# A change to a kernel

A Trainium2 kernel in raw Bass. Each change is traced through the code before it is run; then its result is given, and at the end why.

## The kernel

This version passes the check below. Parts that the changes do not touch are left out, as marked.

~~~python
from contextlib import ExitStack
import concourse.bass as bass
import concourse.mybir as mybir
import numpy as np
F32 = mybir.dt.float32
F32R = mybir.dt.float32r
ALU = mybir.AluOpType
ACT = mybir.ActivationFunctionType
AX = mybir.AxisListType
P = 128
D = 512
NF = D // P
HEADS, HD = 16, 32
GROUPS = HEADS // 4
DFF = 2048
NM = DFF // P
TOK = 512
NB = TOK // P
SUP = 1024
CH = 32
NC = SUP // CH
NU = GROUPS * NC
TC = TOK // CH
TU = GROUPS * TC
K2, V2, Q2, P2, B2 = range(5)
# ... lines 26 to 32 stand in the diff
    j = (p % CH)[:, None]
# ... lines 34 to 42 stand in the diff
PROJ = [("b", 0)] + [(k, g4) for g4 in range(GROUPS) for k in ("v", "q", "k")]
PROJ_AT = {kg: j for j, kg in enumerate(PROJ)}
# ... lines 45 to 48 left out
def solver_slots(systems):
    slots = [[] for _ in range(2 * NC * systems)]
    turn = 1200
    for s in range(1, systems):
        steps = [("turn", n, turn) for n in range(GROUPS)]
        for j in range(1, CH - 1):
            w = 3 * (CH - 1 - j) * j + 64
            steps += [("mul", j, w), ("add", j, w)]
        steps += [("back", n, turn) for n in range(GROUPS)]
        begin, end = max(0, 2 * (NC * (s - 1) - 8)), 2 * (NC * s - 8)
        share = sum(w for _, _, w in steps) / (end - begin - 1)
        credit, at = 0, 0
        for half in range(begin, end):
# ... lines 62 to 71 stand in the diff
    NBLK = T // P
    x_v = a["L0_attn_x"].rearrange("a (t b p) d -> (a t) p b d", b=NB, p=P)
    out_v = out.rearrange("a (t b p) d -> (a t) p b d", b=NB, p=P)
    x1_v = x1_d.rearrange("(t b p) d -> t p b d", b=NB, p=P)
    z_v = z_d.rearrange("(t b p) d -> t p b d", b=NB, p=P)
# ... lines 77 to 87 left out
    def heads(b):
        return b.rearrange("p h j -> p (h j)")
    with ExitStack() as top:
        def sems(names):
            return [top.enter_context(nc.semaphore(n)) for n in names.split()]
        def sbuf(stack, name, shape, dt=F32):
            return stack.enter_context(nc.sbuf_tensor(name, shape, dt))
        bank = [top.enter_context(nc.psum_tensor(f"bank{i}", [P, 512], F32)) for i in range(8)]
        cst = sbuf(top, "cst", [P, C_END])
        win = sbuf(top, "win", [P, NF, P])
        wout = sbuf(top, "wout", [P, D])
        w1t = sbuf(top, "w1t", [P, 8])
        b1t = sbuf(top, "b1t", [P, 8])
        w2t = sbuf(top, "w2t", [P, 8])
        bint = sbuf(top, "bint", [P, 1])
        b2t = sbuf(top, "b2t", [P, 1])
        boutb = sbuf(top, "boutb", [P, D])
# ... lines 105 to 113 stand in the diff
        d_x, d_x1, (p_win, p_wout) = sems("d_x0 d_x1"), sems("d_s0 d_s1"), sems("p_win p_wout")
        d_stage = sems(" ".join(f"d_stage{i}" for i in range(8)))
        STAGED2 = 32
        STAGED3 = [48] * 4 + [16] * 4
        with ExitStack() as st:
            kb2 = [sbuf(st, f"kb{i}", [P, TC, GROUPS, CH]) for i in range(2)]
            vb = sbuf(st, "vb", [P, TC, GROUPS, CH])
            qk = sbuf(st, "qk", [P, 2, TC, GROUPS, CH])
            pb = sbuf(st, "pb", [P, TC, GROUPS, CH])
            rawk = sbuf(st, "rawk", [P, TC, GROUPS, CH])
            kbuf = sbuf(st, "kbuf", [P, TC, GROUPS, CH])
            ltb = sbuf(st, "ltb", [P, TC, GROUPS, CH])
            sq = sbuf(st, "sq", [P, TC, CH])
# ... lines 127 to 133 stand in the diff
            wbeta = rawk[:, 0:4, :, :].rearrange("p k g c -> p k (g c)")
            wp["b"] = sbuf(st, "wb_hi", [P, NF, P], F32R), sbuf(st, "wb_lo", [P, NF, P], F32R)
# ... lines 136 to 158 stand in the diff
        v_bn0, v_ag0, v_nm0, v_xb, v_g, v_x1, v_bn1, v_ag1, v_nm1, v_ri, v_h, v_lo = sems(
            "v_bn0 v_ag0 v_nm0 v_xb v_g v_x1 v_bn1 v_ag1 v_nm1 v_ri v_h v_lo")
        v_bs, v_V, v_K, v_nrm, v_rn, v_kn, v_KT, v_kbT, v_lt, v_P, v_wbc, v_wb, v_wlo = sems(
            "v_bs v_V v_K v_nrm v_rn v_kn v_KT v_kbT v_lt v_P v_wbc v_wb v_wlo")
        o_z, o_rs0, o_rs1, o_ri, o_bg, o_pow, o_kb = sems("o_z o_rs0 o_rs1 o_ri o_bg o_pow o_kb")
        def product(e, o, lhs, rhs, first, last):
# ... lines 165 to 167 left out
        def sp_project(e):
# ... lines 169 to 181 left out
            def store_v(t):
                e.wait_ge(v_V, 4 * t + 4)
                e.dma_start(slot(t, V2), chunked(vb[:, :, :, :])).then_inc(d_v, 16)
# ... lines 185 to 187 left out
            def store_k(t):
                e.wait_ge(v_kn, 4 * t + 4)
                e.dma_start(slot(t, K2), chunked(kb2[t % 2][:, :, :, :])).then_inc(d_k, 16)
# ... lines 191 to 193 left out
            def store_gram(t):
                e.wait_ge(v_lt, 16 * t + 16)
                e.dma_start(lt_d[t // 2, :, (t % 2) * TC:(t % 2 + 1) * TC, :, :], ltb[:, :, :, :]).then_inc(d_lts, 16)
                e.wait_ge(v_P, 16 * t + 16)
                e.dma_start(slot(t, P2), chunked(pb[:, :, :, :])).then_inc(d_p, 16)
            def load_weights(i):
                j = i % 8
# ... lines 201 to 206 stand in the diff
            e.dma_start(wbraw[:, :, :], a["L0_attn_wbeta"].rearrange("(k p) h -> p k h", p=P)).then_inc(d_w1, 16)
            for h in range(4):
                e.dma_start(bbeta[32 * h:32 * h + GROUPS, :],
# ... lines 210 to 217 left out
            for i in range(8, 12):
                load_weights(i)
# ... lines 220 to 230 stand in the diff
                store_q(t)
            store_k(NT - 1)
            store_b(NT - 1)
            store_gram(NT - 1)
        def pe_project(e):
# ... lines 236 to 255 left out
            def hidden(t):
                e.wait_ge(a_xT, 4 * t + 4)
                bank_free(WIN_BANK)
                for f in range(NF):
                    m = e.matmul(bank[WIN_BANK][:, :], win[:, f, :], xT1[:, f, :], start=f == 0, stop=f == NF - 1)
                m.then_inc(p_win, 1)
                released[WIN_BANK] = a_relu, 8 * t + 8
            def ffn_out(t):
                e.wait_ge(v_g, 8 * t + 8)
# ... lines 265 to 271 stand in the diff
                kind, g4 = PROJ[j]
                bk, c = (13 * t + j) % 3, slice(g4 * P, (g4 + 1) * P)
# ... lines 274 to 276 left out
                elif t == 0 and g4 == 0:
# ... lines 278 to 337 left out
        def act_project(e):
# ... lines 339 to 351 left out
                             scale=rs_x1[:, NB * t + b:NB * t + b + 1]).then_inc(a_y1, 1)
            def x_turned(t, f):
# ... lines 354 to 359 stand in the diff
                if f == 0:
                    if t:
# ... lines 362 to 364 left out
                e.activation(hT1[0][:, f, :], bank[H_BANK[f]][:, :], ACT.Copy,
                             scale=ln1[:, f:f + 1]).then_inc(a_hi, 1)
            def relus(t, *hs):
                for h in hs:
                    if h == 0:
                        e.wait_ge(p_win, t + 1)
# ... lines 371 to 418 left out
            def split(i):
                e.wait_ge(d_stage[i % 8], 16 * (i // 8 + 1))
                e.activation(pieces1[i][1], stage1[i % 8], ACT.Copy).then_inc(a_whi, 1)
# ... lines 422 to 511 left out
        def dve_project(e):
# ... lines 513 to 522 left out
            def shift0(t):
                e.wait_ge(o_rs0, 2 * t + 2)
                e.scalar_tensor_tensor(nm1[:, :], mv1[0][:, :, 0], -1.0, rs1[:, :],
                                       ALU.mult, ALU.mult).then_inc(v_nm0, 1)
            def add_bout(t, b):
                i = t % 2
                e.wait_ge(a_y0, 4 * t + b + 1)
                if t == 0 and b == 0:
# ... lines 531 to 547 stand in the diff
                    e.wait_ge(p_wout, 4 * t + b + 1)
                    e.wait_ge(v_xb, 4 * t + b + 1)
                    e.tensor_tensor(X[t % 2][:, b, :], bank[6 + b % 2][:, :], X[t % 2][:, b, :],
                                    ALU.add).then_inc(v_x1, 1)
# ... lines 552 to 561 left out
            def shift1(t):
                u = slice(NB * t, NB * t + NB)
                e.wait_ge(o_rs1, 2 * t + 2)
                e.scalar_tensor_tensor(nm_x1[:, u], mv1[1][:, :, 0], -1.0, rs_x1[:, u],
                                       ALU.mult, ALU.mult).then_inc(v_nm1, 1)
                e.tensor_tensor(ri[:, :], rs_x1[:, u], rs_x1[:, u], ALU.mult).then_inc(v_ri, 1)
                e.wait_ge(v_ri, 3 * t + 1)
                e.tensor_tensor(ri[:, :], ri[:, :], mv1[1][:, :, 1], ALU.mult).then_inc(v_ri, 1)
                e.wait_ge(v_ri, 3 * t + 2)
                e.tensor_scalar(ri[:, :], ri[:, :], RMS_EPS, None, ALU.add).then_inc(v_ri, 1)
            def scale_h(t, b):
# ... lines 573 to 575 left out
                e.tensor_scalar(Y[t % 2][:, b, :], Y[t % 2][:, b, :], ri[:, b:b + 1], None,
                                ALU.mult).then_inc(v_h, 1)
            def h_low(t, f):
                e.wait_ge(a_hi, 4 * t + f + 1)
                e.scalar_tensor_tensor(hT1[1][:, f, :], bank[H_BANK[f]][:, :], ln1[:, f:f + 1], hT1[0][:, f, :],
                                       ALU.mult, ALU.subtract).then_inc(v_lo, 1)
            def turn_beta(t):
# ... lines 583 to 585 left out
                e.transpose(flat(bs[:, :, :]), proj[(13 * t) % 2][:, :]).then_inc(v_bs, 1)
            def turn_v(t, g4):
# ... lines 588 to 591 left out
                e.transpose(vb[:, :, g4, :], blocks(proj[n % 2][:, :])).then_inc(v_V, 1)
# ... lines 593 to 598 left out
            def norms(t, g4):
                e.wait_ge(a_sq, 4 * t + g4 + 1)
                e.tensor_reduce(nrm[:, g4 * TC:(g4 + 1) * TC], sq[:, :, :], AX.X, ALU.add).then_inc(v_nrm, 1)
            def scale_k(t, g4):
                u, n = slice(g4 * TC, (g4 + 1) * TC), 4 * t + g4
                K = kb2[t % 2][:, :, g4, :]
# ... lines 605 to 613 stand in the diff
                e.transpose(qk[:, 1, :, g4, :], K).then_inc(v_KT, 1)
            def turn_kb(t, g4):
                e.wait_ge(o_kb, 4 * t + g4 + 1)
                e.transpose(rawk[:, :, g4, :], kbuf[:, :, g4, :]).then_inc(v_kbT, 1)
            def mask(t, n):
                g4, c = n // 4, slice(4 * (n % 4), 4 * (n % 4) + 4)
                gb = bank[6 + n % 2][:, 0:4 * WIDE].rearrange("p (u s i) -> p u s i", s=2, i=CH)
                e.wait_ge(p_gram, 16 * t + n + 1)
                if t:
                    e.wait_ge(d_lts, 16 * t)
                    e.wait_ge(d_p, 16 * t)
                e.tensor_tensor(ltb[:, c, g4, :], gb[:, :, 1, :], gmask[:, 0:1, :].broadcast_to([P, 4, CH]),
# ... lines 626 to 631 stand in the diff
            e.wait_ge(d_par, PAR)
            e.scalar_tensor_tensor(b1t[:, :], w1t[:, :], bint[:, 0:1], b1t[:, :],
                                   ALU.mult, ALU.add).then_inc(v_fold, 1)
# ... lines 635 to 642 left out
            for h in range(4):
                e.tensor_copy(wbeta[:, :, 32 * h:32 * h + GROUPS], wbraw[:, :, h:HEADS:4]).then_inc(v_wbc, 1)
            e.wait_ge(a_wb, 1)
            e.tensor_tensor(wp["b"][1][:, :, :], wbeta, wp["b"][0][:, :, :], ALU.subtract).then_inc(v_wb, 1)
# ... lines 647 to 682 left out
            for t in range(NT):
# ... lines 684 to 704 left out
                if t + 2 < NT:
                    shift0(t + 2)
# ... lines 707 to 712 stand in the diff
                    mask(t - 1, 5)
                turn_v(t, 1)
# ... lines 715 to 781 left out
        def pool_project(e):
# ... lines 783 to 789 left out
            def deviation1(t):
                u = slice(NB * t, NB * t + NB)
                e.wait_ge(v_ag1, t + 1)
                e.tensor_scalar(rs_x1[:, u], mv1[1][:, :, 1], LN_EPS, None, ALU.add).then_inc(o_rs1, 1)
# ... lines 794 to 798 left out
            def betas(t):
# ... lines 800 to 802 left out
                e.tensor_copy(bg1[t % 2][:, :, :], bs[:, :, 0:GROUPS]).then_inc(o_bg, 1)
            def root(t, g4):
                e.wait_ge(v_nrm, 4 * t + g4 + 1)
                u = slice(g4 * TC, (g4 + 1) * TC)
                e.tensor_tensor(nrm[:, u], nrm[:, u], pos_half.broadcast_to([P, TC]), ALU.pow).then_inc(o_pow, 1)
            def beta_k(t, g4):
                e.wait_ge(v_kn, 4 * t + g4 + 1)
# ... lines 810 to 812 left out
                    e.wait_ge(v_kbT, 4 * (t - 1) + g4 + 1)
                else:
# ... lines 815 to 820 stand in the diff
            deviation0(0)
            deviation1(0)
            inverse(0)
            deviation0(1)
            for t in range(NT):
                betas(t)
# ... lines 827 to 836 stand in the diff
                    deviation1(t + 1)
                root(t, 1)
# ... lines 839 to 845 stand in the diff
        with ExitStack() as st:
            wo = sbuf(st, "wo_hi", [P, NF, D], F32R), sbuf(st, "wo_lo", [P, NF, D], F32R)
            bo = sbuf(st, "bo", [P, D])
            ringA = sbuf(st, "ringA", [P, 4, 3, P])
            ringB = sbuf(st, "ringB", [P, 4, 3, P])
            lt = sbuf(st, "lt", [P, NC, GROUPS, CH])
            xt = [sbuf(st, f"xt{i}", [P, NC, GROUPS, CH]) for i in range(2)]
            sysf = sbuf(st, "sysf", [P, GROUPS, CH * (CH + 1)])
            tmp = sbuf(st, "tmp", [P, GROUPS, 16 * 15])
            nR = [sbuf(st, f"nR{i}", [P, GROUPS, CH]) for i in range(2)]
            de = [sbuf(st, f"de{i}", [P, GROUPS, HD]) for i in range(2)]
            sT = [sbuf(st, f"sT{i}", [P, GROUPS, HD]) for i in range(2)]
            oh = sbuf(st, "oT_hi", [P, GROUPS, P], F32R), sbuf(st, "oT_lo", [P, GROUPS, P], F32R)
            x1b = [sbuf(st, f"x1b{i}", [P, D]) for i in range(2)]
            zb = [sbuf(st, f"zb{i}", [P, D]) for i in range(2)]
        stage2 = [b[:, :] for b in x1b + zb]
        RK, RV, RX = range(3)
        RQ, RP, RB = range(3)
        sysb = sysf[:, :, 0:CH * CH].rearrange("p n (i j) -> p n i j", i=CH)
        diagonal = sysf[:, :, :].rearrange("p n (i x) -> p n i x", x=CH + 1)[:, :, :, 0]
        SLOTS = solver_slots(NS)
        SOLVES = 2 * (CH - 2)
        B_WO, B_R, B_DELTA, B_STATE, B_OUT = 0, (1, 3), (4, 5), 6, (7, 2)
        d_bo, d_lt = sems("d_bo d_lt")
# ... lines 870 to 878 stand in the diff
        def pair_bank(q):
# ... lines 880 to 896 stand in the diff
                e.dma_start(ringB[:, c % 4, :, :], heads_d[c, :, Q2:B2 + 1, :]).then_inc(d_B[c % 4], 16)
            def load_x1(blk):
                i = blk % 2
# ... lines 900 to 931 stand in the diff
                    load_x1(blk + 1)
# ... lines 933 to 943 stand in the diff
            def tiles(out, lhsT, rhs, first):
                for n in range(GROUPS):
                    for h in range(4):
                        r = slice(32 * h, 32 * h + 32)
                        m = e.matmul(out[r, n, :], lhsT[r, n, :], rhs[r, n, :], start=first and n == 0, stop=True,
                                     skip_group_check=True)
                return m
            def split(b):
                return b.rearrange("p (n d) -> p n d", n=GROUPS)
            def place(j):
# ... lines 954 to 956 left out
            def values(j):
                tiles(place(j), split(ringA[:, j, RX, :]), split(ringA[:, j, RV, :]), j % 2 == 0)
            def keys(j):
                tiles(split(bank[B_R[j % 2]][:, 0:P]), split(ringA[:, j, RK, :]), split(ringA[:, j, RX, :]),
                      True).then_inc(p_R, 1)
            def ahead(j):
                values(j)
                keys(j)
            def delta(j):
# ... lines 966 to 973 stand in the diff
                for k in ks:
                    f, (x, y) = k // 3, ((0, 0), (0, 1), (1, 0))[k % 3]
                    m = e.matmul(bank[B_WO][:, :], oh[x][:, f, :], wo[y][:, f, :], start=k == 0, stop=k == 11)
# ... lines 977 to 1019 stand in the diff
                        e.reg_add(now, now, 1)
                        delta(j)
                        if j == 0:
                            e.wait_ge(d_B[0], slot_b)
                            e.wait_ge(v_olo, out)
                            e.reg_add(out, out, 4)
                        out_state(j)
                        if j == 0:
                            e.wait_ge(d_A[2], slot_a)
                            e.wait_ge(d_A[3], slot_a)
# ... lines 1030 to 1035 left out
                        elif j == 3:
                            e.wait_ge(d_A[0], next_a)
                            e.wait_ge(d_A[1], next_a)
                            e.reg_add(next_a, next_a, 32)
                            ahead(0)
                        e.wait_ge(a_delta, now)
                        if j < 3:
                            e.wait_ge(d_B[j + 1], slot_b)
# ... lines 1044 to 1050 left out
                        elif j == 1:
                            e.wait_ge(v_olo, out)
                            e.wait_ge(v_z, out)
                            e.reg_add(out, out, 4)
                            out_product(range(0, 4))
                        elif j == 2:
# ... lines 1057 to 1098 stand in the diff
                             ACT.Copy).then_inc(a_delta, 2)
            def state(c):
                e.wait_ge(p_state, c + 1)
# ... lines 1102 to 1109 stand in the diff
                e.wait_ge(d_x1b[i], 16 * (blk // 2 + 1))
                if blk >= 2:
# ... lines 1112 to 1132 stand in the diff
            normalize(NBLK - 1)
        def dve_delta(e):
            def turn(s, n):
                if n == 0:
                    e.wait_ge(d_lt, 16 * (s + 1))
                if s:
                    e.wait_ge(v_back, 4 * (s - 1) + n + 1)
                e.transpose(sysb[:, n, :, :], lt[:, :, n, :].rearrange("p c i -> p i c")).then_inc(v_turn, 1)
            def back(s, n):
                e.wait_ge(v_sol, SOLVES * (s + 1))
                if n == 0:
# ... lines 1144 to 1151 stand in the diff
                tt = tmp[:, 0:3, 0:rows * j].rearrange("p n (i k) -> p n i k", i=rows)
                if kind == "mul":
                    if j == 1:
                        e.wait_ge(v_turn, 4 * s + 4)
                    else:
                        e.wait_ge(v_sol, n)
                    e.tensor_tensor(tt, N[:, :, j + 1:CH, j:j + 1].broadcast_to([P, 3, rows, j]),
                                    N[:, :, j:j + 1, 0:j].broadcast_to([P, 3, rows, j]), ALU.mult).then_inc(v_sol, 1)
                else:
                    e.wait_ge(v_sol, n + 1)
                    e.tensor_tensor(N[:, :, j + 1:CH, 0:j], N[:, :, j + 1:CH, 0:j], tt, ALU.add).then_inc(v_sol, 1)
            def solver(c, half):
                for s, kind, j in SLOTS[2 * c + half]:
                    if kind == "turn":
                        turn(s, j)
                    elif kind == "back":
                        back(s, j)
                    else:
                        solve(s, kind, j)
            def low(q):
                e.wait_ge(a_ohi, q + 1)
# ... lines 1173 to 1193 stand in the diff
                    low(2 * blk - 1)
                if at == 3:
# ... lines 1196 to 1202 left out
        def pool_delta(e):
            def solve(s, kind, j):
                rows, n = CH - 1 - j, (SOLVES + 1) * s + 2 * j - 1
                N = sysb[:, 3, :, :]
                tt = tmp[:, 3, 0:rows * j].rearrange("p (i k) -> p i k", i=rows)
                if kind == "mul":
                    if j == 1:
                        e.wait_ge(v_turn, 4 * s + 4)
                        e.memset(diagonal, 1.0).then_inc(o_sol, 1)
                    else:
                        e.wait_ge(o_sol, n)
                    e.tensor_tensor(tt, N[:, j + 1:CH, j:j + 1].broadcast_to([P, rows, j]),
                                    N[:, j:j + 1, 0:j].broadcast_to([P, rows, j]), ALU.mult).then_inc(o_sol, 1)
                else:
                    e.wait_ge(o_sol, n + 1)
                    e.tensor_tensor(N[:, j + 1:CH, 0:j], N[:, j + 1:CH, 0:j], tt, ALU.add).then_inc(o_sol, 1)
# ... lines 1219 to 1222 left out
            def add_bo(blk):
                i = blk % 2
                e.wait_ge(a_y2, blk + 1)
                if blk == 0:
                    e.wait_ge(d_bo, 16)
# ... lines 1228 to 1236 stand in the diff
                    add_bo(blk - 1)
                solver(c, 0)
                solver(c, 1)
            add_bo(NBLK - 1)
# ... lines 1241 to 1397 left out
        def act_dense(e):
# ... lines 1399 to 1449 left out
            def split(i):
                e.wait_ge(d_stage[i % 8], STAGED3[i % 8] + 16 * (i // 8 + 1))
                e.activation(pieces3[i][1], stage3[i % 8], ACT.Copy).then_inc(a_whi3, 1)
# ... lines 1453 to 1489 left out
        def dve_dense(e):
# ... lines 1491 to 1541 left out
            def split(i):
                e.wait_ge(a_whi3, i + 1)
                e.tensor_tensor(pieces3[i][2], stage3[i % 8], pieces3[i][1], ALU.subtract).then_inc(v_wlo3, 1)
# ... lines 1545 to 1586 left out
        def pool_dense(e):
# ... lines 1588 to 1590 left out
            def add_x1(t, b):
# ... lines 1592 to 1599 left out
                e.tensor_tensor(z[:, b, :], z[:, b, :], b2b[:, :], ALU.add).then_inc(o_sb, 1)
            def deviation(t):
# ... lines 1602 to 1604 left out
                e.tensor_scalar(rs3[:, :], mv3[:, :, 1], LN_EPS, None, ALU.add).then_inc(o_rs3, 1)
                e.wait_ge(o_rs3, 2 * t + 1)
                e.tensor_tensor(rs3[:, :], rs3[:, :], neg_half, ALU.pow).then_inc(o_rs3, 1)
            def add_bout(t, b):
                e.wait_ge(a_y3, 4 * t + b + 1)
                e.tensor_tensor(Z[t % 2][:, b, :], Z[t % 2][:, b, :], boutb[:, :], ALU.add).then_inc(o_xb3, 1)
# ... lines 1611 to 1624 left out
        block = top.enter_context(nc.Block())
        @block.sync
# ... lines 1627 to 1632 stand in the diff
                e.wait_ge(s, 16 * (NT // 2))
            e.drain().then_inc(done1, 1)
            sp_delta(e)
            e.wait_ge(done2, 4)
            for s in d_z:
                e.wait_ge(s, 16 * (NBLK // 2))
# ... lines 1639 to 1641 left out
        def _(e):
            act_project(e)
            e.drain().then_inc(done1, 1)
# ... lines 1645 to 1648 left out
        def _(e):
            dve_project(e)
            e.drain().then_inc(done1, 1)
# ... lines 1652 to 1655 left out
        def _(e):
            pool_project(e)
            e.drain().then_inc(done1, 1)
# ... lines 1659 to 1662 left out
        def _(e):
            pe_project(e)
            e.drain().then_inc(done1, 1)
# ... lines 1666 to 1672 left out
def kernel(**inputs):
# ... lines 1674 to 1679 left out
    arrays, args = {}, {}
    for name in _INS:
        v = _np.ascontiguousarray(inputs[name])
        arrays[f"in_{name}"] = v
        args[name] = nc.dram_tensor(f"in_{name}", v.shape, _mybir.dt.from_np(v.dtype), kind="ExternalInput").ap()
    arrays["consts"] = shape_constants()
    consts = nc.dram_tensor("consts", arrays["consts"].shape, f32, kind="ExternalInput").ap()
    shape = inputs['L0_attn_x'].shape
    T = shape[1]
    out = nc.dram_tensor("out", shape, f32, kind="ExternalOutput").ap()
    x1_d = nc.dram_tensor("x1_scratch", (T, D), f32).ap()
# ... lines 1691 to 1696 stand in the diff
~~~

## The check

Each version is built for the chip and then run in the instruction-level simulator with its race detector on. The run must end, and the outputs must be finite and agree with the reference within bounds. A version can fail by a data race, a semaphore race, a deadlock, NaN or inf, wrong values, a read of memory that it has not written, or a refusal by the build. The simulator fills memory that was never written with NaN and refuses most reads of bytes that still belong to an earlier tile.

## Change 1, to the kernel above

~~~diff
--- before.py
+++ after.py
@@ -26,7 +26,7 @@
 WIDE = 2 * CH
 LN_EPS, RMS_EPS, NORM_EPS = 1e-5, 1e-6, 1e-6
 SHORT = {"allow_slow_non_contiguous": True}
-C_ID, C_GM, C_BD, C_EYE, C_POW, C_END = 0, 128, 192, 196, 228, 244
+C_ID, C_GM, C_POW, C_END = 0, 128, 192, 204
 def shape_constants():
     c = np.zeros((P, C_END), np.float32)
     p = np.arange(P)
@@ -34,9 +34,7 @@
     i = np.arange(CH)[None, :]
     c[:, C_ID:C_GM] = np.eye(P)
     c[:, C_GM:C_GM + 32] = -1.0 * (j < i)
-    c[:, C_GM + 32:C_BD] = j <= i
-    c[:, C_BD:C_EYE] = (p // 32)[:, None] == np.arange(4)
-    c[:, C_EYE:C_POW] = j == i
+    c[:, C_GM + 32:C_POW] = j <= i
     c[:, C_POW:C_POW + 8] = -0.5
     c[:, C_POW + 8:C_END] = 0.5
     return c
@@ -62,10 +60,10 @@
             credit += share
             while at < len(steps) and (credit > 0 or half == end - 1):
                 credit -= steps[at][2]
-                slots[half].append((s, *steps[at][:2]))
+                slots[half].append((s - 1, *steps[at][:2]))
                 at += 1
     return slots
-def macaron(nc, a, consts, out, x1_d, z_d, heads_d, lt_d):
+def macaron(nc, a, consts, out, x1_d, z_d, heads_d, lt_d, xt_d):
     T = a["L0_attn_x"].shape[1]
     NT, NS = T // TOK, T // SUP
     CHUNKS = NS * NC
@@ -105,9 +103,7 @@
         rs_x1 = sbuf(top, "rs_x1", [P, NBLK])
         nm_x1 = sbuf(top, "nm_x1", [P, NBLK])
         ident = cst[:, C_ID:C_GM]
-        gmask = cst[:, C_GM:C_BD].rearrange("p (s i) -> p s i", s=2)
-        bdmask = cst[:, C_BD:C_EYE]
-        eye = cst[:, C_EYE:C_POW]
+        gmask = cst[:, C_GM:C_POW].rearrange("p (s i) -> p s i", s=2)
         neg_half, pos_half = cst[:, C_POW:C_POW + 4], cst[:, C_POW + 8:C_POW + 9]
         d_par, o_zb2, a_half, v_fold, done1, done2 = sems("d_par o_zb2 a_half v_fold done1 done2")
         PAR = 16 * 15
@@ -127,7 +123,6 @@
             bs = sbuf(st, "bs", [P, TC, CH])
             bg1 = [sbuf(st, f"bg{i}", [P, TC, GROUPS]) for i in range(2)]
             nrm = sbuf(st, "nrm", [P, TU])
-            rn = sbuf(st, "rn", [P, TU])
             stage1 = [every(b[:, 4 * n:4 * n + 4, :, :]) for b in (kbuf, ltb) for n in range(4)]
             wp = {n: (sbuf(st, f"w{n}_hi", [P, NF, D], F32R), sbuf(st, f"w{n}_lo", [P, NF, D], F32R))
                   for n in KINDS}
@@ -136,23 +131,37 @@
             bias = {n: sbuf(st, f"b{n}", [P, GROUPS]) for n in KINDS}
             bbeta = sbuf(st, "bbeta", [P, 1])
             ln1 = sbuf(st, "ln1", [P, NF])
-            wbraw = sbuf(st, "wbraw", [P, NF, HEADS])
             X = [sbuf(st, f"X{i}", [P, NB, D]) for i in range(2)]
             Y = [sbuf(st, f"Y{i}", [P, NB, D]) for i in range(2)]
             xT1 = sbuf(st, "xT", [P, NF, TOK])
             hT1 = sbuf(st, "hT_hi", [P, NF, TOK], F32R), sbuf(st, "hT_lo", [P, NF, TOK], F32R)
             relu1 = [sbuf(st, f"relu{i}", [P, TOK]) for i in range(2)]
-            g1 = [sbuf(st, f"g{i}", [P, TOK]) for i in range(2)]
+            g1 = sbuf(st, "g1", [P, TOK])
             stats1 = [sbuf(st, f"stats{i}", [P, NB, 6]) for i in range(2)]
             mv1 = [sbuf(st, f"mv{i}", [P, NB, 2]) for i in range(2)]
             rs1 = sbuf(st, "rs", [P, NB])
             nm1 = sbuf(st, "nm", [P, NB])
             ri = sbuf(st, "ri", [P, NB])
+            sys0 = sbuf(st, "sys0", [P, CH * (CH + 1)])
+            tmp0 = sbuf(st, "tmp0", [P, 16 * 15])
             proj = [sbuf(st, f"proj{i}", [P, TOK]) for i in range(2)]
+            wbraw = proj[1][:, 0:NF * HEADS].rearrange("p (k h) -> p k h", h=HEADS)
         pieces1 = [(a[f"L0_attn_w{n}"][k * P:(k + 1) * P, :], wp[n][0][:, k, :], wp[n][1][:, k, :])
                    for n in KINDS for k in range(NF)]
         d_w1, d_k, d_v, d_q, d_b, d_p, d_lts = sems("d_w d_k d_v d_q d_b d_p d_lts")
         SMALL1 = 16 * 9
+        AT0, EACH0 = 3, 3
+        lt0 = xT1[:, 0:2, :].rearrange("p f x -> p (f x)").rearrange("p (c i) -> p c i", i=CH)
+        xt0 = xT1[:, 2:4, :].rearrange("p f x -> p (f x)").rearrange("p (c i) -> p c i", i=CH)
+        N0 = sys0[:, 0:CH * CH].rearrange("p (i j) -> p i j", i=CH)
+        diagonal0 = sys0[:, :].rearrange("p (i x) -> p i x", x=CH + 1)[:, :, 0]
+        SOLVES0 = 2 * (CH - 2)
+        d_lt0, d_xt0, v_turn0, v_back0, o_sol0 = sems("d_lt0 d_xt0 v_turn0 v_back0 o_sol0")
+        def group_in(t):
+            n, r = divmod(t - AT0, EACH0)
+            return n if r == 0 and 0 <= n < GROUPS else None
+        def group_out(t):
+            return group_in(t - EACH0)
         p_xt, p_ht, p_proj, p_gram = sems("p_xt p_ht p_proj p_gram")
         a_y0, a_y1, a_xT, a_hi, a_relu, a_ev, a_sq, a_whi, a_wb = sems(
             "a_y0 a_y1 a_xT a_hi a_relu a_ev a_sq a_whi a_wb")
@@ -201,6 +210,17 @@
                 if i >= 8:
                     e.wait_ge(v_wlo, i - 8 + 1)
                 e.dma_start(stage1[j], pieces1[i][0]).then_inc(d_stage[j], 16)
+            def load_system0(t):
+                n = group_in(t)
+                if n is not None:
+                    e.wait_ge(d_lts, 32)
+                    e.wait_ge(p_win, min(t + 2, NT))
+                    e.dma_start(lt0, lt_d[0, :, :, n, :]).then_inc(d_lt0, 16)
+            def store_system0(t):
+                n = group_out(t)
+                if n is not None:
+                    e.wait_ge(v_back0, n + 1)
+                    e.dma_start(xt_d[:, :, n, :].rearrange("c p i -> p c i"), xt0).then_inc(d_xt0, 16)
             load_x(0)
             load_x(1)
             e.wait_ge(o_z, 2)
@@ -220,11 +240,13 @@
             for t in range(NT):
                 if t + 2 < NT:
                     load_x(t + 2)
+                load_system0(t)
                 if t:
                     store_k(t - 1)
                     store_b(t - 1)
                 if t + 1 < NT:
                     store_x1(t + 1)
+                store_system0(t)
                 if t:
                     store_gram(t - 1)
                 store_v(t)
@@ -265,7 +287,7 @@
                 for b in range(NB):
                     bk = 6 + b % 2
                     bank_free(bk)
-                    e.matmul(bank[bk][:, :], g1[t % 2][:, b * P:(b + 1) * P], wout[:, :],
+                    e.matmul(bank[bk][:, :], g1[:, b * P:(b + 1) * P], wout[:, :],
                              start=True, stop=True).then_inc(p_wout, 1)
                     released[bk] = v_x1, 4 * t + b + 1
             def project(t, j):
@@ -354,6 +376,11 @@
                 e.wait_ge(p_xt, 4 * t + f + 1)
                 if t and f == 0:
                     e.wait_ge(p_win, t)
+                if f == 0 and t >= 2:
+                    if group_in(t - 2) is not None:
+                        e.wait_ge(v_turn0, group_in(t - 2) + 1)
+                    if group_out(t - 2) is not None:
+                        e.wait_ge(d_xt0, 16 * (group_out(t - 2) + 1))
                 e.activation(xT1[:, f, :], bank[X_BANK[f]][:, :], ACT.Copy).then_inc(a_xT, 1)
             def h_turned(t, f):
                 e.wait_ge(p_ht, 4 * t + f + 1)
@@ -531,17 +558,16 @@
                     e.wait_ge(a_half, 2)
                 e.tensor_tensor(X[i][:, b, :], X[i][:, b, :], boutb[:, :], ALU.add).then_inc(v_xb, 1)
             def sums(t, *hs):
-                g = g1[t % 2]
                 for h in hs:
                     e.wait_ge(a_relu, 8 * t + h + 1)
                     if h == 0:
-                        if t >= 2:
-                            e.wait_ge(p_wout, 4 * (t - 1))
-                        e.tensor_scalar(g[:, :], relu1[0][:, :], w2t[:, 0:1], b2t[:, 0:1],
+                        if t:
+                            e.wait_ge(p_wout, 4 * t)
+                        e.tensor_scalar(g1[:, :], relu1[0][:, :], w2t[:, 0:1], b2t[:, 0:1],
                                         ALU.mult, ALU.add).then_inc(v_g, 1)
                     else:
                         e.wait_ge(v_g, 8 * t + h)
-                        e.scalar_tensor_tensor(g[:, :], relu1[h % 2][:, :], w2t[:, h:h + 1], g[:, :],
+                        e.scalar_tensor_tensor(g1[:, :], relu1[h % 2][:, :], w2t[:, h:h + 1], g1[:, :],
                                                ALU.mult, ALU.add).then_inc(v_g, 1)
             def add_ffn(t):
                 for b in range(NB):
@@ -605,9 +631,9 @@
                 e.wait_ge(o_pow, n + 1)
                 e.tensor_scalar(nrm[:, u], nrm[:, u], NORM_EPS, None, ALU.add).then_inc(v_rn, 1)
                 e.wait_ge(v_rn, 2 * n + 1)
-                e.reciprocal(rn[:, u], nrm[:, u]).then_inc(v_rn, 1)
+                e.reciprocal(nrm[:, u], nrm[:, u]).then_inc(v_rn, 1)
                 e.wait_ge(v_rn, 2 * n + 2)
-                e.tensor_tensor(K, K, rn[:, u].unsqueeze(2).broadcast_to([P, TC, HD]), ALU.mult).then_inc(v_kn, 1)
+                e.tensor_tensor(K, K, nrm[:, u].unsqueeze(2).broadcast_to([P, TC, HD]), ALU.mult).then_inc(v_kn, 1)
                 e.wait_ge(v_kn, n + 1)
                 if t:
                     e.wait_ge(p_gram, 16 * (t - 1) + 4 * g4 + 4)
@@ -626,6 +652,18 @@
                                 ALU.mult).then_inc(v_lt, 1)
                 e.tensor_tensor(pb[:, c, g4, :], gb[:, :, 0, :], gmask[:, 1:2, :].broadcast_to([P, 4, CH]),
                                 ALU.mult).then_inc(v_P, 1)
+            def system0(t):
+                n = group_out(t)
+                if n is not None:
+                    e.wait_ge(o_sol0, SOLVES0 * (n + 1))
+                    e.wait_ge(p_win, min(t + 2, NT))
+                    e.transpose(xt0.rearrange("p c i -> p i c"), N0).then_inc(v_back0, 1)
+                n = group_in(t)
+                if n is not None:
+                    e.wait_ge(d_lt0, 16 * (n + 1))
+                    if n:
+                        e.wait_ge(v_back0, n)
+                    e.transpose(N0, lt0.rearrange("p c i -> p i c")).then_inc(v_turn0, 1)
             def split(i):
                 e.wait_ge(a_whi, i + 1)
                 e.tensor_tensor(pieces1[i][2], stage1[i % 8], pieces1[i][1], ALU.subtract).then_inc(v_wlo, 1)
@@ -707,6 +745,7 @@
                     add_bout(t + 2, 0)
                 if t + 1 < NT:
                     sums(t + 1, 4, 5)
+                system0(t)
                 turn_k(t, 0)
                 if t:
                     mask(t - 1, 4)
@@ -815,6 +854,26 @@
                     e.wait_ge(v_wlo, 12)
                 e.tensor_tensor(kbuf[:, :, g4, :], kb2[t % 2][:, :, g4, :],
                                 bg1[t % 2][:, :, g4:g4 + 1].broadcast_to([P, TC, HD]), ALU.mult).then_inc(o_kb, 1)
+            def solve0(n, k):
+                j, base = k // 2 + 1, SOLVES0 * n
+                rows = CH - 1 - j
+                tt = tmp0[:, 0:rows * j].rearrange("p (i k) -> p i k", i=rows)
+                if k == 0:
+                    e.wait_ge(v_turn0, n + 1)
+                    e.memset(diagonal0, 1.0)
+                if k:
+                    e.wait_ge(o_sol0, base + k)
+                if k % 2 == 0:
+                    e.tensor_tensor(tt, N0[:, j + 1:CH, j:j + 1].broadcast_to([P, rows, j]),
+                                    N0[:, j:j + 1, 0:j].broadcast_to([P, rows, j]), ALU.mult).then_inc(o_sol0, 1)
+                else:
+                    e.tensor_tensor(N0[:, j + 1:CH, 0:j], N0[:, j + 1:CH, 0:j], tt, ALU.add).then_inc(o_sol0, 1)
+            def system0(t, place):
+                for n in range(GROUPS):
+                    at = 4 * (t - AT0 - EACH0 * n) + place - 2
+                    if 0 <= at < 10:
+                        for k in range(6 * at, 6 * at + 6):
+                            solve0(n, k)
             e.memset(b2t[:, :], 0.0).then_inc(o_zb2, 1)
             e.memset(wbeta, 0.0).then_inc(o_z, 1)
             e.memset(bbeta[:, :], 0.0).then_inc(o_z, 1)
@@ -827,10 +886,12 @@
                 if t:
                     beta_k(t - 1, 2)
                     root(t - 1, 3)
+                system0(t, 0)
                 if t + 2 < NT:
                     deviation0(t + 2)
                 if t:
                     beta_k(t - 1, 3)
+                system0(t, 1)
                 root(t, 0)
                 beta_k(t, 0)
                 if t + 1 < NT:
@@ -839,7 +900,9 @@
                 if t + 1 < NT:
                     inverse(t + 1)
                 beta_k(t, 1)
+                system0(t, 2)
                 root(t, 2)
+                system0(t, 3)
             beta_k(NT - 1, 2)
             root(NT - 1, 3)
             beta_k(NT - 1, 3)
@@ -870,9 +933,8 @@
         d_A, d_B = sems("d_A0 d_A1 d_A2 d_A3"), sems("d_B0 d_B1 d_B2 d_B3")
         d_x1b, d_z = sems("d_xb0 d_xb1"), sems("d_z0 d_z1")
         p_R, p_delta, p_state, p_o, p_wo = sems("p_R p_delta p_state p_o p_wo")
-        a_wohi, a_R0, a_delta, a_state, a_y2, a_ohi = sems(
-            "a_wohi a_R0 a_delta a_state a_y2 a_ohi")
-        v_wolo, v_turn, v_sol, v_back, v_olo, v_z = sems("v_wolo v_turn v_sol v_back v_olo v_z")
+        a_wohi, a_delta, a_state, a_y2, a_ohi = sems("a_wohi a_delta a_state a_y2 a_ohi")
+        v_turn, v_sol, v_back, v_olo, v_z = sems("v_turn v_sol v_back v_olo v_z")
         o_s0, o_sol, o_yb = sems("o_s0 o_sol o_yb")
         def pair_half(b, q):
             return b[:, :, q % 2 * 2 * CH:(q % 2 + 1) * 2 * CH]
@@ -880,17 +942,23 @@
             return bank[B_OUT[q % 2]][:, 0:2 * P].rearrange("p (n t) -> p n t", n=GROUPS)
         def sp_delta(e):
             def load_system(s):
-                if s:
-                    e.wait_ge(v_turn, 4 * s)
+                if s >= 2:
+                    e.wait_ge(v_turn, 4 * (s - 1))
                 e.dma_start(lt[:, :, :, :], lt_d[s]).then_inc(d_lt, 16)
             def load_a(c):
+                chunk = c if c < CHUNKS else c - 4
+                s = chunk // NC
                 if c >= 4:
                     e.wait_ge(p_R, c - 3)
-                if c % NC == 0:
-                    e.wait_ge(v_back, 4 * (c // NC) + 4)
-                e.dma_start(ringA[:, c % 4, RK:RV + 1, :], heads_d[c, :, K2:V2 + 1, :]).then_inc(d_A[c % 4], 16)
-                e.dma_start(ringA[:, c % 4, RX, :],
-                            xt[(c // NC) % 2][:, c % NC, :, :].rearrange("p n i -> p (n i)")).then_inc(d_A[c % 4], 16)
+                if s and c % NC == 0:
+                    e.wait_ge(v_back, 4 * s)
+                e.dma_start(ringA[:, c % 4, RK:RV + 1, :], heads_d[chunk, :, K2:V2 + 1, :]).then_inc(d_A[c % 4], 16)
+                if s:
+                    e.dma_start(ringA[:, c % 4, RX, :],
+                                xt[s % 2][:, chunk % NC, :, :].rearrange("p n i -> p (n i)")).then_inc(d_A[c % 4], 16)
+                else:
+                    e.dma_start(ringA[:, c % 4, RX, :],
+                                xt_d[chunk].rearrange("p n i -> p (n i)")).then_inc(d_A[c % 4], 16)
             def load_b(c):
                 if c >= 4:
                     e.wait_ge(p_o, c - 3)
@@ -900,32 +968,36 @@
                 if blk >= 2:
                     e.wait_ge(a_y2, blk - 1)
                 elif blk == 0:
-                    e.wait_ge(v_wolo, 4)
+                    e.wait_ge(v_z, 16)
                 e.dma_start(x1b[i][:, :], x1_d[blk * P:(blk + 1) * P, :]).then_inc(d_x1b[i], 16)
             def store_z(blk):
                 e.wait_ge(v_z, 8 * blk + 16)
                 e.dma_start(z_d[blk * P:(blk + 1) * P, :], zb[blk % 2][:, :]).then_inc(d_z[blk % 2], 16)
-            load_system(0)
+            for c in range(2):
+                load_a(c)
+            load_b(0)
+            for c in range(2, 4):
+                load_a(c)
+            for c in range(1, 4):
+                load_b(c)
             for k in range(NF):
                 e.dma_start(stage2[k], a["L0_attn_wo"][k * P:(k + 1) * P, :]).then_inc(d_stage[k], 16)
+            load_system(1)
             e.dma_start(bo[:, :], row(a["L0_attn_bo"], D)).then_inc(d_bo, 16)
-            load_system(1)
-            for c in range(4):
-                load_b(c)
-            for c in range(6):
+            for c in range(4, 6):
                 load_a(c)
             load_x1(0)
             load_x1(1)
             for blk in range(NBLK + 1):
                 c = 4 * blk
-                if c % NC == 0 and c // NC + 2 < NS:
-                    load_system(c // NC + 2)
-                if c + 6 < CHUNKS:
+                if c + 6 < CHUNKS + 2:
                     load_a(c + 6)
                 if c + 4 < CHUNKS:
                     load_b(c + 4)
-                if c + 7 < CHUNKS:
+                if c + 7 < CHUNKS + 2:
                     load_a(c + 7)
+                if c % NC == 12 and c // NC + 2 < NS:
+                    load_system(c // NC + 2)
                 if blk >= 2:
                     store_z(blk - 2)
                 if 1 <= blk and blk + 1 < NBLK:
@@ -933,11 +1005,11 @@
                 if c + 5 < CHUNKS:
                     load_b(c + 5)
                     load_b(c + 6)
-                if c + 8 < CHUNKS:
+                if c + 8 < CHUNKS + 2:
                     load_a(c + 8)
                 if c + 7 < CHUNKS:
                     load_b(c + 7)
-                if c + 9 < CHUNKS:
+                if c + 9 < CHUNKS + 2:
                     load_a(c + 9)
             store_z(NBLK - 1)
         def pe_delta(e):
@@ -966,8 +1038,8 @@
                 tiles(place(j), nR[j % 2], sT[j % 2], False).then_inc(p_delta, 1)
             def out_state(j):
                 tiles(outputs(j), sT[j % 2], split(ringB[:, j, RQ, :]), j % 2 == 0)
-            def state(j, first=False):
-                tiles(split(bank[B_STATE][:, 0:P]), split(ringB[:, j, RB, :]), de[j % 2], first).then_inc(p_state, 1)
+            def state(j):
+                tiles(split(bank[B_STATE][:, 0:P]), split(ringB[:, j, RB, :]), de[j % 2], False).then_inc(p_state, 1)
             def out_delta(j):
                 tiles(outputs(j), de[j % 2], split(ringB[:, j, RP, :]), False).then_inc(p_o, 1)
             def out_product(ks):
@@ -977,43 +1049,19 @@
                     if k == 11:
                         m.then_inc(p_wo, 1)
             e.wait_ge(done1, 5)
+            e.wait_ge(o_s0, 1)
+            e.matmul(bank[B_STATE][:, 0:P], heads(sT[0][:, :, :]), heads(sT[0][:, :, :]), start=True, stop=True)
             for j in range(2):
                 e.wait_ge(d_A[j], 32)
                 ahead(j)
-            for j in range(4):
-                if j:
-                    e.wait_ge(a_state, 2 * j)
-                else:
-                    e.wait_ge(o_s0, 1)
-                    e.wait_ge(a_R0, 1)
-                delta(j)
-                e.wait_ge(d_B[j], 16)
-                out_state(j)
-                if j == 0:
-                    e.wait_ge(d_A[2], 32)
-                    ahead(2)
-                elif j == 1:
-                    keys(3)
-                elif j == 3:
-                    e.wait_ge(d_A[0], 64)
-                    ahead(0)
-                e.wait_ge(a_delta, 2 * j + 2)
-                state(j, j == 0)
-                out_delta(j)
-                if j == 0:
-                    e.wait_ge(d_A[3], 32)
-                    values(3)
-                elif j == 3:
-                    e.wait_ge(d_A[1], 64)
-                    ahead(1)
             with e.register("now") as now, e.register("out") as out, e.register("slot_a") as slot_a, \
                     e.register("next_a") as next_a, e.register("slot_b") as slot_b:
-                e.reg_mov(now, 8)
+                e.reg_mov(now, 1)
                 e.reg_mov(out, 4)
-                e.reg_mov(slot_a, 64)
-                e.reg_mov(next_a, 96)
-                e.reg_mov(slot_b, 32)
-                with nc.Fori(1, NBLK - 1, 1, engines=bass.OrderedEngineSet([mybir.EngineType.PE]),
+                e.reg_mov(slot_a, 32)
+                e.reg_mov(next_a, 64)
+                e.reg_mov(slot_b, 16)
+                with nc.Fori(0, NBLK, 1, engines=bass.OrderedEngineSet([mybir.EngineType.PE]),
                              hint_back_edge=True, head_slot={mybir.EngineType.PE: 0}):
                     for j in range(4):
                         e.wait_ge(a_state, now)
@@ -1057,42 +1105,15 @@
                             out_product(range(8, 12))
                         else:
                             ahead(1)
-            for j in range(4):
-                c = CHUNKS - 4 + j
-                e.wait_ge(a_state, 2 * c)
-                delta(j)
-                e.wait_ge(d_B[j], 16 * NBLK)
-                if j == 0:
-                    e.wait_ge(v_olo, 2 * c - 4)
-                out_state(j)
-                if j == 0:
-                    e.wait_ge(d_A[2], 32 * NBLK)
-                    ahead(2)
-                elif j == 1:
-                    keys(3)
-                elif j == 2:
-                    out_product(range(4, 8))
-                e.wait_ge(a_delta, 2 * c + 2)
-                state(j)
-                out_delta(j)
-                if j == 0:
-                    e.wait_ge(d_A[3], 32 * NBLK)
-                    values(3)
-                elif j == 1:
-                    e.wait_ge(v_olo, 2 * c - 2)
-                    e.wait_ge(v_z, 2 * c - 2)
-                    out_product(range(0, 4))
-                elif j == 2:
-                    out_product(range(8, 12))
-            e.wait_ge(v_olo, 2 * CHUNKS)
-            e.wait_ge(v_z, 2 * CHUNKS)
+            e.wait_ge(v_olo, 2 * CHUNKS + 8)
+            e.wait_ge(v_z, 2 * CHUNKS + 8)
             out_product(range(12))
         def act_delta(e):
             def keys(c):
                 e.wait_ge(p_R, c + 1)
                 m = e.activation(heads(nR[c % 2][:, :, :]), bank[B_R[c % 2]][:, 0:P], ACT.Copy, scale=-1.0)
                 if c == 0:
-                    m.then_inc(a_R0, 1)
+                    m.then_inc(a_state, 2)
             def delta(c):
                 e.wait_ge(p_delta, c + 1)
                 e.activation(heads(de[c % 2][:, :, :]), bank[B_DELTA[(c // 2) % 2]][:, c % 2 * P:(c % 2 + 1) * P],
@@ -1102,8 +1123,7 @@
                 e.activation(heads(sT[(c + 1) % 2][:, :, :]), bank[B_STATE][:, 0:P], ACT.Copy).then_inc(a_state, 2)
             def high(q):
                 e.wait_ge(p_o, 2 * q + 2)
-                if q >= 2:
-                    e.wait_ge(p_wo, q // 2)
+                e.wait_ge(p_wo, q // 2 + 1)
                 e.activation(pair_half(oh[0], q), pair_bank(q), ACT.Copy).then_inc(a_ohi, 1)
             def normalize(blk):
                 i = blk % 2
@@ -1112,21 +1132,25 @@
                     e.wait_ge(d_z[i], 16 * (blk // 2))
                 e.activation(zb[i][:, :], x1b[i][:, :], ACT.Identity, bias=nm_x1[:, blk:blk + 1],
                              scale=rs_x1[:, blk:blk + 1]).then_inc(a_y2, 1)
-            e.wait_ge(done1, 5)
-            for k in range(NF):
+            def split_wo(k):
                 e.wait_ge(d_stage[k], STAGED2 + 16)
                 e.activation(wo[0][:, k, :], stage2[k], ACT.Copy).then_inc(a_wohi, 1)
+            e.wait_ge(done1, 5)
+            e.wait_ge(o_s0, 1)
             keys(0)
             for c in range(CHUNKS):
                 blk, at = divmod(c, 4)
+                if at == 3:
+                    high(2 * blk)
                 delta(c)
                 if c + 1 < CHUNKS:
                     keys(c + 1)
                 if at == 0 and blk:
                     high(2 * blk - 1)
-                if at == 3:
-                    high(2 * blk)
                 state(c)
+                if c == 0:
+                    for k in range(NF):
+                        split_wo(k)
                 if at == 0 and blk:
                     normalize(blk - 1)
             high(CHUNKS // 2 - 1)
@@ -1144,8 +1168,8 @@
                     e.wait_ge(o_sol, (SOLVES + 1) * (s + 1))
                     if s >= 2:
                         for j in range(4):
-                            e.wait_ge(d_A[j], 32 * (NC // 4) * (s - 1))
-                e.transpose(xt[s % 2][:, :, n, :].rearrange("p c i -> p i c"), sysb[:, n, :, :]).then_inc(v_back, 1)
+                            e.wait_ge(d_A[j], 32 * (NC // 4) * s)
+                e.transpose(xt[(s + 1) % 2][:, :, n, :].rearrange("p c i -> p i c"), sysb[:, n, :, :]).then_inc(v_back, 1)
             def solve(s, kind, j):
                 rows, n = CH - 1 - j, SOLVES * s + 2 * (j - 1)
                 N = sysb[:, 0:3, :, :]
@@ -1173,21 +1197,16 @@
                 e.tensor_tensor(pair_half(oh[1], q), pair_bank(q), pair_half(oh[0], q), ALU.subtract).then_inc(v_olo, 4)
             def add_out(blk):
                 i = blk % 2
-                e.wait_ge(p_wo, blk + 1)
+                e.wait_ge(p_wo, blk + 2)
                 e.wait_ge(o_yb, blk + 1)
                 e.tensor_tensor(zb[i][:, :], bank[B_WO][:, :], zb[i][:, :], ALU.add).then_inc(v_z, 8)
             e.wait_ge(done1, 5)
-            e.memset(tmp[:, 0, 0:1], 0.0).then_inc(v_z, 8)
-            for n in range(GROUPS):
-                turn(0, n)
-            for j in range(1, CH - 1):
-                solve(0, "mul", j)
-                solve(0, "add", j)
-            for n in range(GROUPS):
-                back(0, n)
+            e.memset(oh[0][:, :, :].bitcast(F32), 0.0)
+            e.memset(oh[1][:, :, :].bitcast(F32), 0.0).then_inc(v_olo, 8)
             for k in range(NF):
                 e.wait_ge(a_wohi, k + 1)
-                e.tensor_tensor(wo[1][:, k, :], stage2[k], wo[0][:, k, :], ALU.subtract).then_inc(v_wolo, 1)
+                m = e.tensor_tensor(wo[1][:, k, :], stage2[k], wo[0][:, k, :], ALU.subtract)
+            m.then_inc(v_z, 16)
             for c in range(CHUNKS):
                 blk, at = divmod(c, 4)
                 if at == 0 and blk:
@@ -1228,9 +1247,6 @@
                 e.tensor_tensor(zb[i][:, :], zb[i][:, :], bo[:, :], ALU.add).then_inc(o_yb, 1)
             e.wait_ge(done1, 5)
             e.memset(sT[0][:, :, :], 0.0).then_inc(o_s0, 1)
-            for j in range(1, CH - 1):
-                solve(0, "mul", j)
-                solve(0, "add", j)
             for c in range(CHUNKS):
                 blk, at = divmod(c, 4)
                 if at == 1 and blk:
@@ -1627,6 +1643,7 @@
         def _(e):
             sp_project(e)
             e.wait_ge(done1, 4)
+            e.wait_ge(d_xt0, 16 * GROUPS)
             for s in (d_k, d_v, d_q, d_b, d_p, d_lts):
                 e.wait_ge(s, 16 * NT)
             for s in d_x1:
@@ -1691,6 +1708,7 @@
     z_d = nc.dram_tensor("z_scratch", (T, D), f32).ap()
     heads_d = nc.dram_tensor("heads_scratch", (T // CH, P, 5, GROUPS * CH), f32).ap()
     lt_d = nc.dram_tensor("lt_scratch", (T // SUP, P, NC, GROUPS, CH), f32).ap()
-    macaron(nc, args, consts, out, x1_d, z_d, heads_d, lt_d)
+    xt_d = nc.dram_tensor("xt_scratch", (NC, P, GROUPS, CH), f32).ap()
+    macaron(nc, args, consts, out, x1_d, z_d, heads_d, lt_d, xt_d)
     r = _run(nc, [arrays], core_ids=[0])
     return r.results[0]["out"]
~~~

### Trace

1. The hunks, in diff order.
- Constants: bdmask and eye dropped; C_POW 192, C_END 204.
- `solver_slots` emits `s - 1`; `macaron` takes `xt_d`.
- SBUF, projection: rn gone, wbraw becomes a view of proj[1], g1 single; sys0 and tmp0 added; lt0/xt0 are views of xT1.
- Semaphores d_lt0, d_xt0, v_turn0, v_back0, o_sol0 added.
- SP gains load_system0/store_system0; ACT x_turned gains waits; DVE and Pool gain system0.
- DVE `sums` and `scale_k` work in place.
- Delta phase: a_R0 and v_wolo gone, load order and loop bounds changed, peeled PE blocks removed, PE zero matmul on B_STATE, oh memsets, v_z and v_olo bases changed, p_wo waits moved by one.
- SP waits d_xt0; xt_d allocated.

2. Constants: 204 - 8 - 4 = 192 holds -0.5 in 192..199 and +0.5 in 200..203. neg_half reads 192..195 and pos_half reads 200. gmask is 64 columns, 128..191. Consistent.

3. SBUF: sys0 takes 1056*4 = 4224 bytes and tmp0 960. Removed are rn 256, wbraw 256, one g1 2048 and 160 of constants, 2720 in all. Net growth is 2464 bytes; the whole total cannot be formed from the printed lines.

4. First-system slots. Group n enters at t = 3, 6, 9, 12 and leaves at 6, 9, 12, 15. Pool `at = 4*(t-3-3n)+place-2`: n=0 gets 0,1 at t=3, 2..5 at t=4, 6..9 at t=5, so k = 0..59 = SOLVES0. Group 3 leaves at t=15, which needs NT >= 16. T is not printed; the constants fit NT = 16.

5. Is xT1 safe as lt0/xt0? The load waits `e.wait_ge(p_win, min(t + 2, NT))`, so hidden(t+1) has read xT. The next writer, x_turned(t+2,0), waits v_turn0 n+1 and, for an output, d_xt0 16*(n+1). The lt_d load waits d_lts 32: at t=3 only store_gram(0) and (1) have been issued, so 32 means both landed. Whether ACT places x_turned(t+2) before work that DVE needs stands in left-out lines.

6. Does `e.memset(diagonal0, 1.0)` without an increment race? The mul/add steps read and write strictly below the diagonal, and each Q7 core does its share in order, so the later o_sol0 count covers it on each core. DVE waits `SOLVES0 * (n + 1)` before transposing. N0 is refilled after v_back0 >= n. No fault there.

7. g1 single: h=0 waits p_wout 4*t, all four reads of the previous tile. In-place reciprocal follows v_rn. Both hold. wbraw in proj[1]: the first eviction into proj[1] is project(0,1), after the beta projection that uses the split of wbraw; the exact wait is left out.

8. PE loop counts. `now` starts at 1: chunk 0 is met by keys(0), which makes a_state 2. For chunk c, now = 2c+1, and a_state passes from 2c to 2c+2 at state(c-1). After +1, a_delta >= 2c+2 needs delta(c). This holds given a second +1 per chunk, which the old start value 8 for chunk 4 implies. slot_a 32, slot_b 16 and next_a 64 fit the first trip. In the last trip, next_a needs loads CHUNKS and CHUNKS+1, which `CHUNKS + 2` supplies.

9. v_olo: DVE starts it at 8 and each low adds 4. Block 0: PE waits 4, then 8; block 1: 12 (low 0), 16 (low 1). Final wait 2*CHUNKS+8 matches. Block 0 multiplies zeroed oh by wo; `wait_ge(v_z, out)` with out 8 waits for the wo split. ACT splits wo after state(0), which PE reaches in j=0, so no cycle. high(0) waits p_wo 1, which PE gives in j=2, before needing delta(3).

10. v_z. Formerly `e.memset(tmp[:, 0, 0:1], 0.0).then_inc(v_z, 8)` set the base to 8 and add_out(blk) brought it to 8+8(blk+1) = 8blk+16. Now `m.then_inc(v_z, 16)` sets the base to 16, so add_out(blk) brings it to 8blk+24. PE: block 2 waits 24 = add_out(0) done, correct. Final PE wait 2*CHUNKS+8 = 8*NBLK+8 = add_out(NBLK-2) done, also correct. The base really is 16.

11. Does store_z follow the new base? It is unchanged: `e.wait_ge(v_z, 8 * blk + 16)`. For blk=0 it waits 16, already met by the wo split; for blk=5 it waits 56, reached by add_out(4), not add_out(5). store_z(blk) therefore does not wait for `e.tensor_tensor(zb[i][:, :], bank[B_WO][:, :], zb[i][:, :], ALU.add)` of its own block.

12. Does something else order it? In the middle, SP passes load_a(4blk+7) first, waiting p_R 4blk+4, keys of chunk 4blk+3. The removed peeled code put keys(3) before the a_delta wait, while the PE v_z wait that proves add_out(blk-2) comes after the a_delta wait; the loop line for keys(3) is left out, so this cover is at best uncertain.

13. The tail settles it. At blk = NBLK-1, c+6 = CHUNKS+2 and no load_a or load_b remains; load_x1 is off too. Then store_z(NBLK-1) waits 8*NBLK+8, which add_out(NBLK-2) reaches. PE's final `e.wait_ge(v_z, 2 * CHUNKS + 8)` is the same value, and only after it come the twelve products, p_wo and add_out(NBLK-1). So SP may issue the DMA reading zb[(NBLK-1) % 2] while DVE still has to write it. Even ACT's normalize of that buffer is not on the path: o_yb is waited on only by add_out. The write of zb and the read by the DMA are unordered.

14. Remaining places. back(s) for s=2 waits d_A 512, the sixteen uses per ring slot of orig systems 0 and 1, before rewriting xt[1]; correct. load_x1(0) waits v_z 16, the whole wo split, before reusing the staging bytes; correct. z is finite in any case, since zb holds stage or normalized data.

15. Weighing: the phase-one reuse of xT1 is closed by printed waits, with ACT order partly unseen. The store_z count is off by one block on every schedule, with certainty at the last block. The detector should report DVE's zb write against the z store; wrong values would follow only after that. Forecast: a data race.

Verdict before the run: it fails with a data race (chance of passing: 4 in 100).

### Result

The version failed with a data race.

~~~text
RaceCondition: Single-core race (core 0)
READ(zb0) without proper synchronization with prior op WRITE(zb0) which is DVE instruction #1819, but this READ is only synchronized with DVE instructions through #1818. The current op is SDMA packets on HWDGE queue of SP (qSPDynamicHW) engines 0,1,2,3,4,5,6,7,8,9,10,11,12,13,14,15 (#211 on engine 0).
Prior Instruction I-12625 : DVE TensorTensor out=[dt.float32@zb0_set:[[512, 128], [1, 512]]] in=[dt.float32@bank0_set:[[512, 128], [1, 512]], dt.float32@zb0_set:[[512, 128], [1, 512]]] op=AluOpType.add  update:S[v_z]+=8
Current Instruction I-455 :  SP DMACopy wait:S[v_z]>=16 out=[dt.float32@z_scratch_set:[[512, 128], [1, 512]]] in=[dt.float32@zb0_set:[[512, 128], [1, 512]]] queue=qSPDynamicHW mode=Copy oob_is_err=True cce_op=AluOpType.bypass single_packet=False ant_dge_precooked=True  update:S[d_z0]+=16
~~~

## Trying a fix

Step 11 found this. SP's `wait:S[v_z]>=16` is store_z(0), while DVE #1819, the unsynchronized write of zb0, is add_out(0), which raises v_z from 16 to 24. The wait has to count the new base: `8 * blk + 24`.

~~~diff
--- before.py
+++ after.py
@@ -972,5 +972,5 @@
                 e.dma_start(x1b[i][:, :], x1_d[blk * P:(blk + 1) * P, :]).then_inc(d_x1b[i], 16)
             def store_z(blk):
-                e.wait_ge(v_z, 8 * blk + 16)
+                e.wait_ge(v_z, 8 * blk + 24)
                 e.dma_start(z_d[blk * P:(blk + 1) * P, :], zb[blk % 2][:, :]).then_inc(d_z[blk % 2], 16)
             for c in range(2):
~~~

Each store now waits for its own add_out: 24 for block 0, and 8*NBLK+16 for the last, which is the final v_z count. PE's waits already use the base of 16. SP again waits for the same event as before the change, so a new deadlock is unlikely. The first race may have hidden a later fault in the shifted system slots, the extra ring loads or the tail; the printed counts there agree. Chance of passing: 85 in 100.

The patched version passed the check.

The run confirms the repair: the patched version passed, so no second fault showed in the check; it was not run on a chip. The patch cures the fault, because each `store_z` waits for the count that its own `add_out` reaches. It gives up no part of the change and no valid overlap. The printed code shows no other wait on v_z to mend.

## Why change 1 failed

The rule comes from the code: a threshold orders a read after a write only if it cannot be reached before that write's own increment or a later one that covers it. Before the change the base of 8 made `e.wait_ge(v_z, 8 * blk + 16)` exact, and for the last block that alone protected the store. A chip could be harmed: the Trainium skill's overview page treats engines as ordered only by semaphores, so the store can send z out before the add (not run).

The trace in hindsight. The forecast was right. Steps 10 and 11 decided it, and both hold.

Step 12 left open whether the p_R wait covers a middle block, because the loop's keys(3) line is left out. The message settles it for block 0: SP was ordered only through DVE instruction #1818. Step 13 argued the race at the last block; the detector met the same fault earlier, at block 0.

ACT's order in step 5, the wbraw wait in step 7 and "the constants fit NT = 16" in step 4 rest on left-out lines or a guess. The patched version changes only the `store_z` threshold, so no other fault had to be removed for the check.

To carry over. When a change alters what is added to a semaphore, recompute every wait on it, including those on queues whose lines the change leaves alone, and check that each threshold is still reached, and not before the increment it is meant to await, unless another wait already gives that order.
